# Start-up schedule of the Scalar and Vector engines reworked: chunk 2's first layer-norm statistics moved to ScalarE, and the evacuations, gates and output adds of the first units reordered

A Trainium2 kernel in raw Bass, reviewed for correctness before it was run.

## The reference

~~~python
import numpy as np
import jax
import jax.numpy as jnp
def _softmax(x, axis=-1):
    return jax.nn.softmax(x, axis=axis)
def _gelu(x):
    return jax.nn.gelu(x, approximate=True)
def _silu(x):
    return jax.nn.silu(x)
def _sigmoid(x):
    return jax.nn.sigmoid(x)
def _layernorm(x, axis=-1, eps=1e-05):
    m = jnp.mean(x, axis=axis, keepdims=True)
    v = jnp.var(x, axis=axis, keepdims=True)
    return (x - m) / jnp.sqrt(v + eps)
def _scatter_add(tgt, idx, src, axis=0):
    return tgt.at[idx].add(src)
def _segment_sum(src, seg, n):
    return jax.ops.segment_sum(src, seg, n)
kernel_name = 'mk_adaln_d1_jaxref_r2_c5599c'
def setup_inputs(seed: int=0):
    np.random.seed(seed)
    _w = jnp.asarray
    def _L0_attn_setup():
        import jax, jax.numpy as jnp
        import numpy as np
        DT = 0.01
        OMEGA_MAX = 100.0
        key = jax.random.key(seed)
        ks = jax.random.split(key, 7)
        B, T, D, M = (4, 2048, 512, 64)
        N = 2 * M
        u = jax.random.normal(ks[0], (B, T, D), dtype=jnp.float32)
        W_omega = jax.random.normal(ks[1], (M, D), dtype=jnp.float32) * 0.02
        b_omega = jnp.ones((M,), dtype=jnp.float32)
        W_zeta = jax.random.normal(ks[2], (M, D), dtype=jnp.float32) * 0.02
        b_zeta = jnp.zeros((M,), dtype=jnp.float32)
        W_B = jax.random.normal(ks[3], (N, D), dtype=jnp.float32) * (0.1 / np.sqrt(D))
        b_B = jnp.zeros((N,), dtype=jnp.float32)
        C = jax.random.normal(ks[4], (D, N), dtype=jnp.float32) * 0.01
        D_mat = jax.random.normal(ks[5], (D, D), dtype=jnp.float32) * 0.01
        return dict(u=u, W_omega=W_omega, b_omega=b_omega, W_zeta=W_zeta, b_zeta=b_zeta, W_B=W_B, b_B=b_B, C=C, D_mat=D_mat)
    _L0_attn_in = _L0_attn_setup()
    def _L0_ffn_setup():
        import jax, jax.numpy as jnp
        import numpy as np
        DIM = 512
        def _reference_tuple_inner(x, W_r, W_k, W_v, mu_r, mu_k):
            B, T, C = x.shape
            x_prev = jnp.concatenate([jnp.zeros((B, 1, C), x.dtype), x[:, :-1, :]], axis=1)
            xr = mu_r * x + (1.0 - mu_r) * x_prev
            xk = mu_k * x + (1.0 - mu_k) * x_prev
            r = jax.nn.sigmoid(jnp.einsum('btc,dc->btd', xr, W_r))
            k = jnp.einsum('btc,dc->btd', xk, W_k)
            k_act = jnp.square(jax.nn.relu(k))
            out = r * jnp.einsum('btc,dc->btd', k_act, W_v)
            new_state = x[:, -1, :]
            return (out, new_state)
        key = jax.random.key(seed)
        ks = jax.random.split(key, 6)
        B, T, C = (8, 1024, DIM)
        x = jax.random.normal(ks[0], (B, T, C), dtype=jnp.float32)
        s = 1.0 / np.sqrt(C)
        W_r = jax.random.uniform(ks[1], (C, C), jnp.float32, -s, s)
        W_k = jax.random.uniform(ks[2], (C, C), jnp.float32, -s, s)
        W_v = jax.random.uniform(ks[3], (C, C), jnp.float32, -s, s)
        mu_r = jax.random.uniform(ks[4], (C,), jnp.float32)
        mu_k = jax.random.uniform(ks[5], (C,), jnp.float32)
        return {'x': x, 'W_r': W_r, 'W_k': W_k, 'W_v': W_v, 'mu_r': mu_r, 'mu_k': mu_k}
    _L0_ffn_in = _L0_ffn_setup()
    _L0_c = _w((lambda *s: np.random.randn(*s).astype(np.float32) * 0.05)(4, 512))
    _L0_wmod = _w((lambda *s: np.random.randn(*s).astype(np.float32) * 0.05)(512, 6 * 512) * 512 ** (-0.5))
    _d = {'L0_attn_u': _L0_attn_in['u'], 'L0_attn_W_omega': _L0_attn_in['W_omega'], 'L0_attn_b_omega': _L0_attn_in['b_omega'], 'L0_attn_W_zeta': _L0_attn_in['W_zeta'], 'L0_attn_b_zeta': _L0_attn_in['b_zeta'], 'L0_attn_W_B': _L0_attn_in['W_B'], 'L0_attn_b_B': _L0_attn_in['b_B'], 'L0_attn_C': _L0_attn_in['C'], 'L0_attn_D_mat': _L0_attn_in['D_mat'], 'L0_ffn_W_r': _L0_ffn_in['W_r'], 'L0_ffn_W_k': _L0_ffn_in['W_k'], 'L0_ffn_W_v': _L0_ffn_in['W_v'], 'L0_ffn_mu_r': _L0_ffn_in['mu_r'], 'L0_ffn_mu_k': _L0_ffn_in['mu_k'], 'L0_c': _L0_c, 'L0_wmod': _L0_wmod}
    _x0 = _d['L0_attn_u']
    _d['L0_attn_u'] = jax.random.normal(jax.random.fold_in(jax.random.key(seed), 1), (4, 2048, 512), dtype=_x0.dtype)
    del _x0
    return _d
def reference(L0_attn_u, L0_attn_W_omega, L0_attn_b_omega, L0_attn_W_zeta, L0_attn_b_zeta, L0_attn_W_B, L0_attn_b_B, L0_attn_C, L0_attn_D_mat, L0_ffn_W_r, L0_ffn_W_k, L0_ffn_W_v, L0_ffn_mu_r, L0_ffn_mu_k, L0_c, L0_wmod):
    def _L0_attn_ref(u, W_omega, b_omega, W_zeta, b_zeta, W_B, b_B, C, D_mat):
        import jax, jax.numpy as jnp
        import numpy as np
        DT = 0.01
        OMEGA_MAX = 100.0
        B, T, D = u.shape
        M = W_omega.shape[0]
        omega = jax.nn.softplus(jnp.einsum('btd,md->btm', u, W_omega) + b_omega)
        omega = jnp.clip(omega, 0.0001, OMEGA_MAX)
        zeta = jax.nn.sigmoid(jnp.einsum('btd,md->btm', u, W_zeta) + b_zeta)
        A = omega * omega
        S = 1.0 / (1.0 + DT * DT * A)
        d = 1.0 - zeta
        F = jnp.einsum('btd,nd->btn', u, W_B) + b_B
        def step(x, inp):
            A_t, S_t, d_t, F_t = inp
            z = x[:, :M]
            y = x[:, M:]
            z_new = d_t * (S_t * z - DT * A_t * S_t * y)
            y_new = d_t * (DT * S_t * z + S_t * y)
            x_new = jnp.concatenate([z_new, y_new], axis=-1) + F_t
            return (x_new, x_new)
        x0 = jnp.zeros((B, 2 * M), dtype=u.dtype)
        tm = lambda a: jnp.swapaxes(a, 0, 1)
        _, xs = jax.lax.scan(step, x0, (tm(A), tm(S), tm(d), tm(F)))
        xs = jnp.swapaxes(xs, 0, 1)
        y = jnp.einsum('btn,dn->btd', xs, C) + jnp.einsum('bte,de->btd', u, D_mat)
        return y
    def _L0_ffn_ref(x, W_r, W_k, W_v, mu_r, mu_k):
        import jax, jax.numpy as jnp
        import numpy as np
        DIM = 512
        def _reference_tuple_inner(x, W_r, W_k, W_v, mu_r, mu_k):
            B, T, C = x.shape
            x_prev = jnp.concatenate([jnp.zeros((B, 1, C), x.dtype), x[:, :-1, :]], axis=1)
            xr = mu_r * x + (1.0 - mu_r) * x_prev
            xk = mu_k * x + (1.0 - mu_k) * x_prev
            r = jax.nn.sigmoid(jnp.einsum('btc,dc->btd', xr, W_r))
            k = jnp.einsum('btc,dc->btd', xk, W_k)
            k_act = jnp.square(jax.nn.relu(k))
            out = r * jnp.einsum('btc,dc->btd', k_act, W_v)
            new_state = x[:, -1, :]
            return (out, new_state)
        return _reference_tuple_inner(x, W_r, W_k, W_v, mu_r, mu_k)[0]
    x = L0_attn_u
    mod = (_silu(L0_c) @ L0_wmod).reshape(L0_c.shape[0], 6, 1, -1)
    sa, ca, ga, sb, cb, gb = (mod[:, 0], mod[:, 1], mod[:, 2], mod[:, 3], mod[:, 4], mod[:, 5])
    ga = (2 * (ga >= 0) - 1) * jnp.maximum(jnp.abs(ga), 0.25)
    gb = (2 * (gb >= 0) - 1) * jnp.maximum(jnp.abs(gb), 0.25)
    h = _layernorm(x, axis=-1) * (1 + ca) + sa
    x = x + ga * _L0_attn_ref(h, L0_attn_W_omega, L0_attn_b_omega, L0_attn_W_zeta, L0_attn_b_zeta, L0_attn_W_B, L0_attn_b_B, L0_attn_C, L0_attn_D_mat)
    h = _layernorm(x, axis=-1) * (1 + cb) + sb
    x = x + gb * _L0_ffn_ref(h, L0_ffn_W_r, L0_ffn_W_k, L0_ffn_W_v, L0_ffn_mu_r, L0_ffn_mu_k)
    return x
_drawn_inputs = setup_inputs
def setup_inputs(seed=0):
    import zlib
    import numpy as np
    out = dict(_drawn_inputs(seed))
    spreads = {'L0_attn_b_omega': (1.0, 0.6), 'L0_attn_b_zeta': (0.0, 0.8), 'L0_attn_b_B': (0.0, 0.8)}
    factors = {'L0_attn_W_omega': 8.0,
     'L0_attn_W_zeta': 8.0,
     'L0_attn_W_B': 8.0,
     'L0_attn_C': 8.0,
     'L0_ffn_W_r': 8.0,
     'L0_ffn_W_k': 3.042,
     'L0_ffn_W_v': 2.768,
     'L0_ffn_mu_r': 8.0,
     'L0_ffn_mu_k': 5.032}
    for name, (base, spread) in spreads.items():
        noise = np.random.default_rng([zlib.crc32(name.encode()), seed]).standard_normal(out[name].shape)
        drawn = base * np.exp(spread * noise) if base else spread * noise
        out[name] = jnp.asarray(drawn.astype(out[name].dtype))
    for name, factor in factors.items():
        out[name] = (out[name] * factor).astype(out[name].dtype)
    return out
~~~

## The kernel before

This version passed the check below.

Parts that the change does not touch are left out, as marked.

~~~python
from contextlib import ExitStack
import numpy as np
import concourse.bass as bass
from concourse import mybir
F32 = mybir.dt.float32
F32R = mybir.dt.float32r
ALU = mybir.AluOpType
ACT = mybir.ActivationFunctionType
B, T, D, M = 4, 2048, 512, 64
P = 128
KC = D // P
CHUNK, UNIT, HALF = 512, 256, 256
CPB = T // CHUNK
UPB = T // UNIT
NCHUNK, NUNIT = B * CPB, B * UPB
TPU, TPC = UNIT // P, CHUNK // P
TOP = 4
DT, OMEGA_MIN, OMEGA_MAX, EPS, GATE_MIN = 0.01, 1e-4, 100.0, 1e-5, 0.25
EXP_CAP = 1e30
A_K, A_R, B_K, B_R, FIRST_K, FIRST_R, SHIFT, NTAB = 0, 4, 8, 12, 16, 20, 24, 28
STEP_ZETA, STEP_OMEGA, STEP_RECIPROCAL = 1, 3, 5
STEP_PREFIX = STEP_RECIPROCAL + 11 + 4 * (TOP - 1) + 5 * ((HALF >> TOP).bit_length() - 1)
STEP_ROOTS = STEP_PREFIX + 6
STEPS = STEP_ROOTS + 2 * (TOP - 1) + 5
EDGES = 2 + 3 * (UPB - 1)
ACT_LN1 = (1, 3, 4)
LAST = ((0, slice(0, D)), (1, slice(0, D // 2)), (1, slice(D // 2, D)))
WARM = (20, 8)
def build(nc, d):
    ctx = ExitStack()
    with ctx:
        def sb(name, shape, dt=F32):
            return ctx.enter_context(nc.sbuf_tensor(name, shape, dt))
        def sem(name):
            return ctx.enter_context(nc.semaphore(name))
        proj = [sb(f"proj_{n}", [P, KC, 256], F32R) for n in ("hi", "lo")]
        wd = [sb(f"wd_{n}", [P, KC, D], F32R) for n in ("hi", "lo")]
        wc = [sb(f"wc_{n}", [P, D], F32R) for n in ("hi", "lo")]
        wk = [sb(f"wk_{n}", [P, KC, D], F32R) for n in ("hi", "lo")]
        wr = [sb(f"wr_{n}", [P, KC, D], F32R) for n in ("hi", "lo")]
        wv = [sb(f"wv_{n}", [P, KC, D], F32R) for n in ("hi", "lo")]
        ident = sb("ident", [P, P])
        scan_bias = sb("scan_bias", [P, 4])
        y_bias = sb("y_bias", [P, 1])
        mu = sb("mu", [P, 2, KC])
        one_minus_mu = sb("one_minus_mu", [P, 2, KC])
        silu_c = sb("silu_c", [P, KC, B])
        c_in = sb("c_in", [P, KC, B])
        warm = sb("warm", [P, 512], mybir.dt.bfloat16)
        tab_h = sb("tab_h", [P, B, 2 * KC])
        tab_m = sb("tab_m", [P, B, NTAB])
        cb1 = sb("cb1", [P, B, KC])
        cur_h = sb("cur_h", [P, 2 * KC])
        cur_m = sb("cur_m", [P, NTAB])
        gate_a = sb("gate_a", [P, D])
        gate_b = sb("gate_b", [P, D])
        minus_half = sb("minus_half", [P, TPC])
        x_in = sb("x_in", [P, TPC, D])
        gate_cols = sb("gate_cols", [P, 3, 2, B * D // P])
        sum1 = sb("sum1", [P, TPC])
        norm_bias1 = sb("norm_bias1", [P, TPC])
        neg_mean1 = sb("neg_mean1", [P, TPC])
        sq1 = sb("sq1", [P, TPC])
        var1 = sb("var1", [P, TPC])
        bn_parts = sb("bn_parts", [P, TPC, 6])
        bn = sb("bn", [P, TPC, 2])
        square_out1 = sb("square_out1", [P, 2, D], mybir.dt.bfloat16)
        square_out2 = sb("square_out2", [P, 2, D], mybir.dt.bfloat16)
        rstd1 = sb("rstd1", [P, TPC])
        h_full = sb("h_full", [P, KC, CHUNK])
        h = [[sb(f"h_{n}{i}", [P, KC, CHUNK], F32R) for n in ("hi", "lo")] for i in range(2)]
        x2 = sb("x2", [P, 4, TPU, D])
        sum2 = sb("sum2", [P, 2, TPU])
        neg_mean2 = sb("neg_mean2", [P, 2, TPU])
        sq2 = sb("sq2", [P, 2, TPU])
        var2 = sb("var2", [P, 2, TPU])
        rstd2 = sb("rstd2", [P, 2, TPU])
# ... lines 78 to 80 left out
        with nc.sbuf_tensor("stage_mix", [P, 2, KC, D], F32) as stage_mix:
            pass
        mixs = [[sb(f"mix_{n}_{w}", [P, KC, UNIT], F32R) for w in ("hi", "lo")] for n in "kr"]
        with nc.sbuf_tensor("stage_kk", [P, KC, D], F32) as stage_kk:
            pass
        kks = [sb(f"kk_{m}", [P, KC, UNIT], F32R) for m in ("hi", "lo")]
        with nc.sbuf_tensor("stage_out", [P, KC, D], F32) as stage_out:
# ... lines 88 to 103 left out
        xss = [sb(f"xs_{m}", [P, CHUNK], F32R) for m in ("hi", "lo")]
        x2_a, x2_b = (x2[:, i:i + 2].rearrange("p a t n -> p (a t) n") for i in (0, 2))
        mix_place = mix_full[:, :].rearrange("p a k t -> p (a k t)").rearrange("p (k n) -> p k n", k=KC)
        STAGE = {"sa": x2_a, "ca": x2_b, "proj": kk[:, :, :].rearrange("p a (c t) -> p (a c) t", c=2),
                 "wd": stage_out, "wc": xs, "ga": x2_a, "gb": mix_place, "cb": stage_mix[:, 1], "sb": mix_place,
                 "wk": stage_mix[:, 0], "wr": x2_b, "wv": stage_kk}
        def banks(name):
            return ctx.enter_context(nc.psum_tensor(name, [P, 2, 512], F32))
# ... lines 112 to 115 left out
        s_in = {what: sem(f"s_in_{what}") for what in STAGE}
        s_weight_hi = {what: sem(f"s_{what}_hi") for what in ("proj", "wc", "wd", "wk", "wr", "wv")}
        s_weight_lo = {what: sem(f"s_{what}_lo") for what in ("proj", "wc", "wd", "wk", "wr", "wv")}
        s_mod = {what: sem(f"s_mod_{what}") for what in ("sa", "ca", "sb", "cb", "ga", "gb")}
        s_row_of = {what: sem(f"s_row_{what}") for what in ("sa", "ca", "sb", "cb")}
# ... lines 121 to 187 left out
        ROW = {"sa": f0_rows[:, 0, :], "ca": f0_rows[:, 1, :], "cb": f0_rows[:, 1, :], "sb": rt[0:B, 0, :]}
        MOD_PART = {"sa": 0, "ca": 1, "ga": 2, "sb": 3, "cb": 4, "gb": 5}
        WEIGHTS = {"proj": proj, "wd": wd, "wc": wc, "wk": wk, "wr": wr, "wv": wv}
# ... lines 191 to 194 left out
        def _(sp):
            def x0_half(i):
                sp.dma_start(x_in[:, 2 * i:2 * i + 2, :], x_rows[0][:, 2 * i:2 * i + 2, :]).then_inc(s_x0[i], 16)
            def mod_in(what):
                sp.dma_start(STAGE[what][:, :, :], mod_piece(MOD_PART[what])).then_inc(s_in[what], 16)
# ... lines 200 to 215 left out
            sp.wait_ge(s_t1, KC)
            sp.dma_start(x_in[:, :, :], x_rows[1]).then_inc(s_xin, 16)
            mod_in("cb")
            sp.wait_ge(s_mod["gb"], 1)
# ... lines 220 to 227 left out
            for u in range(2):
                sp.dma_start(x2[:, u], x_units[u]).then_inc(s_x2in[u], 16)
            sp.wait_ge(s_rows, 32)
            for g in range(2):
# ... lines 232 to 239 left out
            sp.wait_ge(s_t1, 2 * KC)
            sp.dma_start(x_in[:, :, :], x_rows[2]).then_inc(s_xin, 16)
            sp.wait_ge(s_weight_hi["wr"], 1)
            sp.wait_ge(s_weight_lo["wr"], 1)
            sp.dma_start(x2[:, 2], x_units[2]).then_inc(s_x2in[2], 16)
            sp.wait_ge(s_t1, 3 * KC)
            sp.dma_start(x_in[:, :, :], x_rows[3]).then_inc(s_xin, 16)
            sp.sem_inc(s_stored, 16)
            for u in range(NUNIT):
# ... lines 249 to 252 left out
                if u + 3 < NUNIT:
                    sp.wait_ge(s_stored, u * 16 + 16)
                    sp.dma_start(x2[:, (u + 3) % 4], x_units[u + 3]).then_inc(s_x2in[(u + 3) % 4], 16)
                if s % 2 == 1 and u // 2 + 4 < NCHUNK:
                    q = u // 2 + 4
                    sp.wait_ge(s_t1, q * KC)
                    sp.dma_start(x_in[:, :, :], x_rows[q]).then_inc(s_xin, 16)
                if u + 1 == NUNIT:
                    for n, (i, cols) in enumerate(LAST):
                        sp.wait_ge(s_out, u * TPU + TPU + n + 1)
                        sp.dma_start(out_units[u][:, i, cols], x2[:, u % 4, i, cols]).then_inc(s_stored, 16)
                    break
                sp.wait_ge(s_out, u * TPU + 2 * TPU)
                sp.dma_start(out_units[u], x2[:, u % 4]).then_inc(s_stored, 16)
                if s + 1 == UPB and b + 1 < B:
                    sp.dma_start(gate_b[:, :], rows[1, b + 1:b + 2, :].partition_broadcast(P)).then_inc(s_gate_b, 16)
            sp.wait_ge(s_stored, 16 * (NUNIT + len(LAST)))
        @block.tensor
        def _(pe):
# ... lines 272 to 288 left out
            def projections(q):
# ... lines 290 to 292 left out
                for m in range(2):
                    product(ps_pt[:, m, :],
                            [[proj[w][:, k, m * P:(m + 1) * P] for k in range(KC)] for w in range(2)],
                            [[h_q[w][:, k, :] for k in range(KC)] for w in range(2)]).then_inc(s_p, 1)
            def h_part(u, banks, tiles=range(TPU)):
                h_q, at = h[(u // 2) % 2], (u % 2) * UNIT
                for i in tiles:
                    t = slice(at + i * P, at + (i + 1) * P)
                    product(banks[:, i, :], [[h_q[w][:, k, t] for k in range(KC)] for w in range(2)],
                            [[wd[w][:, k, :] for k in range(KC)] for w in range(2)], acc1=False)
            def states_part(u, banks, tiles=range(TPU)):
                for i in tiles:
                    t = slice((u % 2) * UNIT + i * P, (u % 2) * UNIT + (i + 1) * P)
                    product(banks[:, i, :], [[xss[w][:, t]] for w in range(2)],
                            [[wc[w][:, :]] for w in range(2)], acc0=False).then_inc(s_cd, 1)
            def t2_blocks(u):
                pe.wait_ge(s_xn2, u * TPU + TPU)
                for k in range(KC):
# ... lines 311 to 314 left out
                    mm.then_inc(s_t2, 1)
            def keep_busy(bank, count):
                for _ in range(count):
                    pe.matmul(bank, warm[:, 0:P], warm[:, :], start=True, stop=True)
# ... lines 319 to 412 left out
            def v_piece(out, i, cols):
                product(out,
                        [[kks[w][:, k, i * P:(i + 1) * P] for k in range(KC)] for w in range(2)],
                        [[wv[w][:, k, cols] for k in range(KC)] for w in range(2)]).then_inc(s_v, 1)
            def v_product(u):
                pe.wait_ge(s_kk_hi, u * 2 + 2)
                pe.wait_ge(s_kk_lo, u * 2 + 2)
                if u == 0:
                    pe.wait_ge(s_weight_lo["wv"], 1)
                if u == NUNIT - 1:
                    for n, (i, cols) in enumerate(LAST):
# ... lines 424 to 472 left out
                k_product(u)
                if u + 1 < NUNIT:
                    transposed_mixes_in(u + 1)
                if u % 2 == 0:
                    if q + 2 < NCHUNK:
                        projections(q + 2)
                    r_product(u)
                    if u + 2 < NUNIT:
                        cd_product(u + 2)
                else:
                    if u + 2 < NUNIT:
                        cd_product(u + 2)
                    if q + 3 < NCHUNK:
                        t1_first_half(q + 3)
                    r_product(u, ps_kr if u + 1 < NUNIT else ps_tv)
                    if q + 3 < NCHUNK:
                        rest_transposed_in(q + 3)
                v_product(u)
        @block.scalar
        def _(act):
            def sums1(q):
                act.wait_ge(s_xin, q * 16)
                for i in range(TPC):
                    act.activation(x_in[:, i, :], x_in[:, i, :], ACT.Identity, accum_out=sum1[:, i:i + 1])\
                       .then_inc(s_sum1, 1)
                act.wait_ge(s_sum1, (ACT_LN1.index(q) + 1) * TPC)
                act.activation(neg_mean1[:, :], sum1[:, :], ACT.Identity, scale=-1.0 / D).then_inc(s_mean1, 1)
            def squares(x, neg_mean, scratch, out, count, s_sq):
                for i in range(out.shape[1]):
                    if count + i >= 2:
                        act.wait_ge(s_sq, count + i - 1)
                    act.activation(scratch[:, i % 2, :], x[:, i, :], ACT.Square, bias=neg_mean[:, i:i + 1],
                                   accum_out=out[:, i:i + 1]).then_inc(s_sq, 1)
            def squares1(q):
                act.wait_ge(s_mean1, q + 1)
                squares(x_in, neg_mean1, square_out1, sq1, q * TPC, s_sq1)
            def statistics2(u):
                act.wait_ge(s_x2, u * TPU + TPU)
                act.activation(neg_mean2[:, u % 2, :], sum2[:, u % 2, :], ACT.Identity, scale=-1.0 / D)\
                   .then_inc(s_mean2, 1)
                act.wait_ge(s_mean2, u + 1)
                squares(x2[:, u % 4], neg_mean2[:, u % 2], square_out2, sq2[:, u % 2], u * TPU, s_sq2)
            def normalise1(q, tiles=range(TPC)):
                act.wait_ge(s_norm_bias1, q + 1)
                for i in tiles:
                    mm = act.activation(x_in[:, i, :], x_in[:, i, :], ACT.Identity, bias=norm_bias1[:, i:i + 1],
                                        scale=rstd1[:, i:i + 1])
                mm.then_inc(s_xn1, 1)
            def h_blocks(q, ks):
                if q % CPB == 0:
                    act.wait_ge(s_cur_h, q // CPB + 1)
                if q:
                    act.wait_ge(s_h_lo, q * KC)
                for k in ks:
                    act.wait_ge(s_t1, q * KC + k + 1)
                    src = ps_tv if q == 1 and k >= 2 else ps_pt
                    act.activation(h_full[:, k, :], src[:, k % 2, :], ACT.Identity,
                                   bias=cur_h[:, KC + k:KC + k + 1], scale=cur_h[:, k:k + 1]).then_inc(s_h, 1)
            def h_high(q, ks):
                if q >= 2:
                    act.wait_ge(s_cd, q * TPC - TPC)
                for k in ks:
                    if q == 0 and k >= 2:
                        act.wait_ge(s_h_rest, k - 1)
                    else:
                        act.wait_ge(s_h, h_done(q, k))
                    act.activation(h[q % 2][0][:, k, :], h_full[:, k, :], ACT.Identity).then_inc(s_h_hi, 1)
            def angles_first():
                lower, upper = slice(0, M), slice(M, 2 * M)
                halves = [(slice(n * M, n * M + M), slice(n * HALF, (n + 1) * HALF)) for n in range(2)]
                act.wait_ge(s_p, 1)
                for to, cols in halves:
                    mm = act.activation(om_exp[to, :], ps_pt[lower, 0, cols], ACT.Abs, bias=scan_bias[lower, 0:1])
                mm.then_inc(s_abs, 1)
                for to, cols in halves:
                    act.activation(ze[to, :], ps_pt[upper, 0, cols], ACT.Exp, bias=scan_bias[upper, 1:2])
                act.wait_ge(s_abs, 1)
                act.activation(om_exp[:, :], om_exp[:, :], ACT.Exp, scale=-1.0).then_inc(s_wexp, 1)
                for to, cols in halves:
                    mm = act.activation(om_pos[to, :], ps_pt[lower, 0, cols], ACT.Relu, bias=scan_bias[lower, 0:1])
                mm.then_inc(s_pev, 1)
                act.wait_ge(s_wexp, 1)
                act.activation(om_exp[:, :], om_exp[:, :], ACT.Ln, bias=1.0).then_inc(s_softln, 1)
            lower, upper = slice(0, M), slice(M, 2 * M)
            halves = [(slice(n * M, n * M + M), slice(n * HALF, (n + 1) * HALF)) for n in range(2)]
            def omega_out(q):
                act.wait_ge(s_rec, (q - 1) * STEPS + STEP_RECIPROCAL)
                act.wait_ge(s_p, q * 2 + 1)
                for to, cols in halves:
                    act.activation(om_pos[to, :], ps_pt[lower, 0, cols], ACT.Relu, bias=scan_bias[lower, 0:1])
                    act.activation(om_exp[to, :], ps_pt[lower, 0, cols], ACT.Abs, bias=scan_bias[lower, 0:1])
            def zeta_and_b_out(q):
                for to, cols in halves:
                    act.activation(ze[to, :], ps_pt[upper, 0, cols], ACT.Exp, bias=scan_bias[upper, 1:2])
                act.wait_ge(s_p, q * 2 + 2)
                if q == 1:
                    act.wait_ge(s_cols["cb"], 1)
                for to, cols in halves:
                    act.activation(f0[to, q % 2, 0, :], ps_pt[lower, 1, cols], ACT.Identity,
                                   bias=scan_bias[lower, 2:3])
                    mm = act.activation(f0[to, q % 2, 1, :], ps_pt[upper, 1, cols], ACT.Identity,
                                        bias=y_bias[upper, :], scale=1.0 / DT)
                mm.then_inc(s_pev, 1)
            def projections_out(q):
                omega_out(q)
                zeta_and_b_out(q)
            def softplus_parts(q):
                act.wait_ge(s_pev, q + 1)
                act.activation(om_exp[:, :], om_exp[:, :], ACT.Exp, scale=-1.0).then_inc(s_wexp, 1)
                act.wait_ge(s_wexp, q + 1)
                act.activation(om_exp[:, :], om_exp[:, :], ACT.Ln, bias=1.0).then_inc(s_softln, 1)
            def squared_angle(q):
                act.wait_ge(s_rec, q * STEPS + STEP_OMEGA)
                act.activation(hh[:, :], om_pos[:, :], ACT.Square, scale=DT).then_inc(s_hh, 1)
            def states_out_first():
                for half in range(2):
                    frm, cols = slice(half * M, half * M + M), slice(half * HALF, (half + 1) * HALF)
                    if half == 0:
                        act.wait_ge(s_rec, STEPS)
                        act.wait_ge(s_weight_lo["wc"], 1)
                    act.activation(xs[0:M, cols], state[frm, 0, 1:HALF + 1], ACT.Identity)
                    act.activation(xs[M:2 * M, cols], state[frm, 1, 1:HALF + 1], ACT.Identity, scale=DT)\
                       .then_inc((s_xs_first, s_xs)[half], 1)
                    act.wait_ge((s_xs_first, s_xs)[half], 1)
                    act.activation(xss[0][:, cols], xs[:, cols], ACT.Identity)\
                       .then_inc((s_xs_first_hi, s_xs_hi)[half], 1)
            def states_out(q):
                act.wait_ge(s_rec, q * STEPS + STEPS)
                if q:
                    act.wait_ge(s_xs_lo, q)
                for half in range(2):
                    frm, cols = slice(half * M, half * M + M), slice(half * HALF, (half + 1) * HALF)
                    act.activation(xs[0:M, cols], state[frm, 0, 1:HALF + 1], ACT.Identity)
                    mm = act.activation(xs[M:2 * M, cols], state[frm, 1, 1:HALF + 1], ACT.Identity, scale=DT)
                mm.then_inc(s_xs, 1)
                if q:
                    act.wait_ge(s_cd, q * TPC)
                act.wait_ge(s_xs, q + 1)
                act.activation(xss[0][:, :], xs[:, :], ACT.Identity).then_inc(s_xs_hi, 1)
# ... lines 612 to 643 left out
            def relu_squared(u):
# ... lines 645 to 649 left out
                else:
                    act.wait_ge(s_weight_lo["wv"], 1)
                for i in range(2):
                    act.wait_ge(s_kk, u * 2 + i + 1)
                    act.activation(kks[0][:, 2 * i:2 * i + 2, :], kk[:, i, :].rearrange("p (c t) -> p c t", c=2),
                                   ACT.Identity).then_inc(s_kk_hi, 1)
            def tanh(u):
                act.wait_ge(s_out, u * TPU + TPU)
                src = ps_kr if u + 1 < NUNIT else ps_tv
                for i in range(TPU):
                    act.wait_ge(s_r, u * TPU + i + 1)
                    act.activation(rt[:, i, :], src[:, i, :], ACT.Tanh, scale=0.5).then_inc(s_rt, 1)
            def weight_high(what):
                act.wait_ge(s_in[what], 48 if what == "proj" else 16)
                hi = WEIGHTS[what][0]
# ... lines 665 to 680 left out
            act.sem_inc(s_rt, TPU)
            act.wait_ge(s_c, 16)
            act.activation(silu_c[:, :, :], c_in[:, :, :], ACT.Exp, scale=-1.0).then_inc(s_silu, 1)
            act.wait_ge(s_const, 48)
            act.activation(y_bias[:, :], scan_bias[:, 3:4], ACT.Identity, scale=1.0 / DT).then_inc(s_y_bias, 1)
            mod_row_out("sa", ps_tv[0:B, 0, :])
            normalise1(0, (0, 1))
            weight_high("proj")
            mod_row_out("ca", ps_tv[0:B, 1, :])
            h_blocks(0, (0, 1))
            h_high(0, range(KC))
            weight_high("wd")
            row_out("gb", ps_tv[0:B, 1, :], kk[0:B, 1, :])
            weight_high("wc")
            angles_first()
            squared_angle(0)
            row_out("ga", ps_tv[0:B, 0, :], kk[0:B, 0, :])
            sums1(1)
            mod_row_out("cb", ps_kr[0:B, 0, :])
            squares1(1)
            weight_high("wk")
            normalise1(1)
            weight_high("wr")
            mod_row_out("sb", ps_kr[0:B, 1, :])
            h_blocks(1, range(KC))
            h_high(1, range(KC))
            states_out_first()
            weight_high("wv")
            statistics2(0)
            omega_out(1)
            shifted(0)
            mix_high(0, 0)
            statistics2(1)
            mix_high(0, 1)
            zeta_and_b_out(1)
            relu(0)
            shifted(1)
            relu_squared(0)
            softplus_parts(1)
            normalise1(2)
            squared_angle(1)
            mix_high(1, 0)
            tanh(0)
            h_blocks(2, (0, 1))
            mix_high(1, 1)
            h_high(2, (0, 1))
            relu(1)
            h_blocks(2, (2, 3))
            h_high(2, (2, 3))
            relu_squared(1)
            sums1(3)
            squares1(3)
            projections_out(2)
            softplus_parts(2)
            states_out(1)
            squared_angle(2)
            tanh(1)
            normalise1(3)
            statistics2(2)
            h_blocks(3, (0, 1))
            shifted(2)
            mix_high(2, 0)
            h_high(3, (0, 1))
            mix_high(2, 1)
            h_blocks(3, (2, 3))
            h_high(3, (2, 3))
            statistics2(3)
            for u in range(2, NUNIT):
                q = u // 2
                next_mix, next_cd, next_t1 = u + 1 < NUNIT, u + 2 < NUNIT, q + 3 < NCHUNK
                relu(u)
                if next_mix:
                    shifted(u + 1)
                if u % 2 == 0:
                    relu_squared(u)
                    if next_mix:
                        mix_high(u + 1, 0)
                    if q + 3 in ACT_LN1:
                        sums1(q + 3)
                        squares1(q + 3)
                    if next_cd:
                        states_out(q + 1)
                    tanh(u)
                    if next_mix:
                        mix_high(u + 1, 1)
                    if q + 2 < NCHUNK:
# ... lines 767 to 769 left out
                    if next_cd:
                        statistics2(u + 2)
                    if next_t1:
                        normalise1(q + 3)
                else:
                    relu_squared(u)
# ... lines 776 to 780 left out
                    if next_cd:
                        statistics2(u + 2)
                    if next_mix:
                        mix_high(u + 1, 1)
                    tanh(u)
                    if next_t1:
                        h_blocks(q + 3, (2, 3))
                        h_high(q + 3, (2, 3))
        @block.vector
        def _(dve):
# ... lines 791 to 870 left out
            def normalise2(u):
                dve.wait_ge(s_rstd2, u + 1)
                for i in range(TPU):
                    dve.tensor_scalar(xn2[:, i, :], x2[:, u % 4, i, :], neg_mean2[:, u % 2, i:i + 1],
                                      rstd2[:, u % 2, i:i + 1], ALU.add, ALU.mult).then_inc(s_xn2, 1)
                    yield
            def statistics1(q):
                dve.wait_ge(s_xin, q * 16)
                dve.wait_ge(s_norm_bias1, q)
                done = (q - sum(c < q for c in ACT_LN1)) * TPC
                for i in range(TPC):
                    dve.bn_stats(bn_parts[:, i, :], x_in[:, i, :]).then_inc(s_bn, 1)
                    yield
                for i in range(TPC):
                    dve.wait_ge(s_bn, done + i + 1)
                    dve.bn_aggr(bn[:, i, :], bn_parts[:, i, :]).then_inc(s_sq1, 1)
                    yield
                dve.wait_ge(s_sq1, q * TPC + TPC)
                dve.tensor_scalar(neg_mean1[:, :], bn[:, :, 0], -1.0, None, ALU.mult).then_inc(s_mean1, 1)
                yield
            def gated_tanh(u):
# ... lines 892 to 898 left out
            def read_out(u):
                for i in range(TPU):
# ... lines 901 to 904 left out
                    yield
            def add_out(u):
                for i in range(TPU):
                    dve.wait_ge(s_rv, u * TPU + TPU + i + 1)
                    dve.tensor_tensor(x2[:, u % 4, i, :], x2[:, u % 4, i, :], rt[:, i, :], ALU.add).then_inc(s_out, 1)
                    yield
            def last_out():
                u = NUNIT - 1
                for n, (i, cols) in enumerate(LAST):
# ... lines 914 to 917 left out
                    dve.tensor_tensor(x2[:, u % 4, i, cols], x2[:, u % 4, i, cols], rt[:, i, cols], ALU.add)\
                       .then_inc(s_out, 1)
            def tmp(t, *shape):
                n = int(np.prod(shape))
                if len(shape) == 3:
# ... lines 923 to 1081 left out
            def run(*steps):
                for g in steps:
                    for _ in g:
                        pass
            def take(steps, count):
                for _ in range(count):
                    next(steps, None)
            def beside(steps, main, per):
                for _ in main:
                    take(steps, per)
# ... lines 1092 to 1147 left out
            def weight_low(what):
# ... lines 1149 to 1153 left out
                else:
                    low(lo[:, :, :], src[:, :, :], hi[:, :, :], s_weight_lo[what])
            for i in range(TPC):
                dve.wait_ge(s_x0[i // 2], 16)
                dve.bn_stats(bn_parts[:, i, :], x_in[:, i, :]).then_inc(s_bn, 1)
            for i in range(TPC):
                dve.wait_ge(s_bn, i + 1)
                dve.bn_aggr(bn[:, i, :], bn_parts[:, i, :]).then_inc(s_sq1, 1)
            dve.wait_ge(s_sq1, TPC)
            dve.tensor_scalar(neg_mean1[:, :], bn[:, :, 0], -1.0, None, ALU.mult).then_inc(s_mean1, 1)
            dve.wait_ge(s_mean1, 1)
            dve.wait_ge(s_rstd1, 1)
            for i in (2, 3):
                mm = dve.tensor_scalar(x_in[:, i, :], x_in[:, i, :], neg_mean1[:, i:i + 1], rstd1[:, i:i + 1],
                                       ALU.add, ALU.mult)
            mm.then_inc(s_xn1_rest, 1)
# ... lines 1170 to 1188 left out
                mm = dve.tensor_scalar(f0[to, 0, 1, :], ps_pt[M:2 * M, 1, cols], 1.0 / DT, y_bias[M:2 * M, :],
                                       ALU.mult, ALU.add)
            mm.then_inc(s_f0, 1)
            dve.wait_ge(s_f0, 1)
            rec, later = recurrence(0), recurrence(1)
            take(rec, 38)
            beside(rec, gates(), 3)
            run(rec)
            for half, s_hi, s_lo in ((0, s_xs_first_hi, s_xs_first_lo), (1, s_xs_hi, s_xs_lo)):
                run(h_low(1, (2 * half, 2 * half + 1)))
                cols = slice(half * HALF, (half + 1) * HALF)
                dve.wait_ge(s_hi, 1)
                low(xss[1][:, cols], xs[:, cols], xss[0][:, cols], s_lo)
            run(residual(0))
            run(mixer_table())
            half_low("wk", 0)
            run(normalise2(0))
            half_low("wk", 1)
            first_residual = residual(1, ps_kr, rt)
            take(first_residual, 2)
            run(mixes(0))
            run(mix_low(0, 0))
            run(first_residual)
            weight_low("wr")
            run(mix_low(0, 1))
            run(normalise2(1))
            weight_low("wv")
            run(statistics1(2))
            run(mixes(1))
            run(k_low(0))
            take(later, 12)
            run(mix_low(1, 0))
            take(later, 7)
            beside(later, gated_tanh(0), 1)
            run(mix_low(1, 1))
            beside(later, read_out(0), 1)
            beside(later, h_low(2, (0, 1)), 1)
            take(later, 4)
            beside(later, h_low(2, (2, 3)), 1)
            beside(later, add_out(0), 1)
            beside(later, k_low(1), 2)
            run(later)
            later = recurrence(2)
            take(later, 3)
            run(states_low(1))
            run(residual(2))
            run(gated_tanh(1))
            run(read_out(1))
            run(normalise2(2))
            take(later, 5)
            run(mixes(2))
            run(mix_low(2, 0))
            beside(later, residual(3), 1)
            beside(later, add_out(1), 1)
            run(mix_low(2, 1))
            beside(later, h_low(3, (0, 1)), 1)
            run(normalise2(3))
            beside(later, h_low(3, (2, 3)), 1)
            rec = later
            for u in range(2, NUNIT):
                q, b, s = u // 2, u // UPB, u % UPB
                next_mix, next_cd, next_t1 = u + 1 < NUNIT, u + 2 < NUNIT, q + 3 < NCHUNK
                if s + 1 == UPB and next_mix:
                    new_columns(b + 1, tab_m, cur_m, s_cur_m)
                if u % 2 == 0:
                    if u > 2:
                        beside(rec, read_out(u - 1), 2)
                        beside(rec, add_out(u - 1), 2)
                    if next_t1 and q + 3 not in ACT_LN1:
                        beside(rec, statistics1(q + 3), 1)
                    elif not next_t1:
                        run(rec)
                    if next_mix:
                        beside(rec, mixes(u + 1), 1)
                    beside(rec, k_low(u), 2)
                    run(rec)
                    rec = recurrence(q + 2) if q + 2 < NCHUNK else iter(())
# ... lines 1266 to 1270 left out
                    if next_mix:
                        run(mix_low(u + 1, 1))
                    take(rec, 1)
                    if next_cd:
                        run(residual(u + 2))
                    take(rec, 2)
                    out_of_banks = read_out(u)
                    take(out_of_banks, 1)
                    take(rec, 2)
                    run(out_of_banks)
                    if next_cd:
                        beside(rec, normalise2(u + 2), 1)
                    take(rec, 4)
                else:
                    if s // 2 + 3 == CPB and next_t1:
                        new_columns(b + 1, tab_h, cur_h, s_cur_h)
                    beside(rec, add_out(u - 1), 2)
                    if next_mix:
                        beside(rec, mixes(u + 1), 1)
                    if next_cd:
                        beside(rec, residual(u + 2), 1)
                    beside(rec, k_low(u), 1)
                    if next_mix:
                        run(mix_low(u + 1, 0))
                    if next_t1:
                        beside(rec, h_low(q + 3, (0, 1)), 1)
                    if next_mix:
                        run(mix_low(u + 1, 1))
                    if next_cd:
                        beside(rec, normalise2(u + 2), 1)
                    beside(rec, gated_tanh(u), 1)
                    if next_t1:
                        beside(rec, h_low(q + 3, (2, 3)), 1)
            last_out()
        @block.gpsimd
        def _(pool):
            def rstd_of(sq, var, rstd, index, s_sq, s_var, s_rstd):
                n = sq.shape[1]
                pool.wait_ge(s_sq, index * n + n)
                pool.tensor_scalar(var[:, :], sq[:, :], 1.0 / D, EPS, ALU.mult, ALU.add).then_inc(s_var, 1)
                pool.wait_ge(s_var, index + 1)
                pool.tensor_tensor(rstd[:, :], var[:, :], minus_half[:, 0:n], ALU.pow).then_inc(s_rstd, 1)
            def rstd1_of(q):
                if q in ACT_LN1:
                    rstd_of(sq1, var1, rstd1, q, s_sq1, s_var1, s_rstd1)
                else:
                    pool.wait_ge(s_sq1, q * TPC + TPC)
                    pool.tensor_scalar(var1[:, :], bn[:, :, 1], 1.0, EPS, ALU.mult, ALU.add).then_inc(s_var1, 1)
                    pool.wait_ge(s_var1, q + 1)
                    pool.tensor_tensor(rstd1[:, :], var1[:, :], minus_half[:, :], ALU.pow).then_inc(s_rstd1, 1)
                pool.wait_ge(s_rstd1, q + 1)
                pool.wait_ge(s_mean1, q + 1)
                pool.tensor_tensor(norm_bias1[:, :], neg_mean1[:, :], rstd1[:, :], ALU.mult).then_inc(s_norm_bias1, 1)
            def rstd2_of(u):
                rstd_of(sq2[:, u % 2], var2[:, u % 2], rstd2[:, u % 2], u, s_sq2, s_var2, s_rstd2)
            pool.memset(minus_half[:, :], -0.5).then_inc(s_pool_const, 1)
            pool.wait_ge(s_pool_const, 1)
# ... lines 1328 to 1341 left out
def kernel(**inputs):
# ... lines 1343 to 1349 left out
    arrays = {
# ... lines 1351 to 1353 left out
        "scan_bias": np.ascontiguousarray(np.stack(
            [np.tile(v, 2) for v in (a("attn_b_omega"), a("attn_b_zeta"), b_b[:M], b_b[M:])], axis=1)),
# ... lines 1356 to 1364 left out
    dram = {k: nc.dram_tensor(f"in_{k}", v.shape, F32, kind="ExternalInput").ap() for k, v in arrays.items()}
    dram["gate_rows"] = nc.dram_tensor("gate_rows", [2, B, D], F32, kind="Internal").ap()
    dram["out"] = nc.dram_tensor("out", [B * T, D], F32, kind="ExternalOutput").ap()
# ... lines 1368 to 1371 left out
~~~

## The change

The change takes load off VectorE during the pipeline's start. Chunk 2's first layer-norm statistics move to ScalarE by adding 2 to `ACT_LN1`, with `squares1` split into two halves that interleave with the mix work. The zeta and B evacuations are separated so that `relu(0)` can free its banks sooner. `states_out(1)` and `tanh(1)` are pulled ahead of `projections_out(2)`, and VectorE's add of unit 0's output moves off the path to `recurrence(1)`'s end.

~~~diff
--- before.py
+++ after.py
@@ -22,9 +22,9 @@
 STEP_PREFIX = STEP_RECIPROCAL + 11 + 4 * (TOP - 1) + 5 * ((HALF >> TOP).bit_length() - 1)
 STEP_ROOTS = STEP_PREFIX + 6
 STEPS = STEP_ROOTS + 2 * (TOP - 1) + 5
 EDGES = 2 + 3 * (UPB - 1)
-ACT_LN1 = (1, 3, 4)
+ACT_LN1 = (1, 2, 3, 4)
 LAST = ((0, slice(0, D)), (1, slice(0, D // 2)), (1, slice(D // 2, D)))
 WARM = (20, 8)
 def build(nc, d):
     ctx = ExitStack()
@@ -496,23 +496,23 @@
                     act.activation(x_in[:, i, :], x_in[:, i, :], ACT.Identity, accum_out=sum1[:, i:i + 1])\
                        .then_inc(s_sum1, 1)
                 act.wait_ge(s_sum1, (ACT_LN1.index(q) + 1) * TPC)
                 act.activation(neg_mean1[:, :], sum1[:, :], ACT.Identity, scale=-1.0 / D).then_inc(s_mean1, 1)
-            def squares(x, neg_mean, scratch, out, count, s_sq):
-                for i in range(out.shape[1]):
+            def squares(x, neg_mean, scratch, out, count, s_sq, tiles):
+                for i in tiles:
                     if count + i >= 2:
                         act.wait_ge(s_sq, count + i - 1)
                     act.activation(scratch[:, i % 2, :], x[:, i, :], ACT.Square, bias=neg_mean[:, i:i + 1],
                                    accum_out=out[:, i:i + 1]).then_inc(s_sq, 1)
-            def squares1(q):
+            def squares1(q, tiles=range(TPC)):
                 act.wait_ge(s_mean1, q + 1)
-                squares(x_in, neg_mean1, square_out1, sq1, q * TPC, s_sq1)
+                squares(x_in, neg_mean1, square_out1, sq1, q * TPC, s_sq1, tiles)
             def statistics2(u):
                 act.wait_ge(s_x2, u * TPU + TPU)
                 act.activation(neg_mean2[:, u % 2, :], sum2[:, u % 2, :], ACT.Identity, scale=-1.0 / D)\
                    .then_inc(s_mean2, 1)
                 act.wait_ge(s_mean2, u + 1)
-                squares(x2[:, u % 4], neg_mean2[:, u % 2], square_out2, sq2[:, u % 2], u * TPU, s_sq2)
+                squares(x2[:, u % 4], neg_mean2[:, u % 2], square_out2, sq2[:, u % 2], u * TPU, s_sq2, range(TPU))
             def normalise1(q, tiles=range(TPC)):
                 act.wait_ge(s_norm_bias1, q + 1)
                 for i in tiles:
                     mm = act.activation(x_in[:, i, :], x_in[:, i, :], ACT.Identity, bias=norm_bias1[:, i:i + 1],
@@ -560,11 +560,12 @@
                 act.wait_ge(s_p, q * 2 + 1)
                 for to, cols in halves:
                     act.activation(om_pos[to, :], ps_pt[lower, 0, cols], ACT.Relu, bias=scan_bias[lower, 0:1])
                     act.activation(om_exp[to, :], ps_pt[lower, 0, cols], ACT.Abs, bias=scan_bias[lower, 0:1])
-            def zeta_and_b_out(q):
+            def zeta_out(q):
                 for to, cols in halves:
                     act.activation(ze[to, :], ps_pt[upper, 0, cols], ACT.Exp, bias=scan_bias[upper, 1:2])
+            def b_out(q):
                 act.wait_ge(s_p, q * 2 + 2)
                 if q == 1:
                     act.wait_ge(s_cols["cb"], 1)
                 for to, cols in halves:
@@ -574,9 +575,10 @@
                                         bias=y_bias[upper, :], scale=1.0 / DT)
                 mm.then_inc(s_pev, 1)
             def projections_out(q):
                 omega_out(q)
-                zeta_and_b_out(q)
+                zeta_out(q)
+                b_out(q)
             def softplus_parts(q):
                 act.wait_ge(s_pev, q + 1)
                 act.activation(om_exp[:, :], om_exp[:, :], ACT.Exp, scale=-1.0).then_inc(s_wexp, 1)
                 act.wait_ge(s_wexp, q + 1)
@@ -704,17 +706,21 @@
             mod_row_out("sb", ps_kr[0:B, 1, :])
             h_blocks(1, range(KC))
             h_high(1, range(KC))
             states_out_first()
-            weight_high("wv")
+            sums1(2)
             statistics2(0)
             omega_out(1)
+            squares1(2, (0, 1))
             shifted(0)
             mix_high(0, 0)
+            squares1(2, (2, 3))
+            weight_high("wv")
             statistics2(1)
             mix_high(0, 1)
-            zeta_and_b_out(1)
+            zeta_out(1)
             relu(0)
+            b_out(1)
             shifted(1)
             relu_squared(0)
             softplus_parts(1)
             normalise1(2)
@@ -729,15 +735,15 @@
             h_high(2, (2, 3))
             relu_squared(1)
             sums1(3)
             squares1(3)
+            states_out(1)
+            tanh(1)
             projections_out(2)
+            statistics2(2)
+            normalise1(3)
             softplus_parts(2)
-            states_out(1)
             squared_angle(2)
-            tanh(1)
-            normalise1(3)
-            statistics2(2)
             h_blocks(3, (0, 1))
             shifted(2)
             mix_high(2, 0)
             h_high(3, (0, 1))
@@ -1212,9 +1218,8 @@
             weight_low("wr")
             run(mix_low(0, 1))
             run(normalise2(1))
             weight_low("wv")
-            run(statistics1(2))
             run(mixes(1))
             run(k_low(0))
             take(later, 12)
             run(mix_low(1, 0))
@@ -1224,19 +1229,18 @@
             beside(later, read_out(0), 1)
             beside(later, h_low(2, (0, 1)), 1)
             take(later, 4)
             beside(later, h_low(2, (2, 3)), 1)
-            beside(later, add_out(0), 1)
             beside(later, k_low(1), 2)
             run(later)
             later = recurrence(2)
-            take(later, 3)
             run(states_low(1))
             run(residual(2))
             run(gated_tanh(1))
             run(read_out(1))
+            run(add_out(0))
             run(normalise2(2))
-            take(later, 5)
+            take(later, 8)
             run(mixes(2))
             run(mix_low(2, 0))
             beside(later, residual(3), 1)
             beside(later, add_out(1), 1)
~~~

## The check

The check is the build for the chip, then a run in the instruction-level simulator with its race detector on. The run must end, and the outputs must be finite and agree with the reference within bounds. The ways it can end:

A. it passes
B. a data race: two accesses to the same memory (SBUF, PSUM or DRAM) that nothing orders, a PSUM bank conflict among them
C. a semaphore race: a wait that different increments can meet, or an increment or clear that is not ordered with a wait and can change what the wait sees
D. deadlock or hang: instructions wait on each other for ever, whether the build finds the cycle, the simulator stops, or the run times out
E. NaN or inf turns up in an output or on the way
F. wrong values: finite, but they differ from the reference by more than the check allows
G. a read of memory that was never written or still holds another tile's data, or an access out of bounds
H. the build refuses the kernel: no space, an operand or instruction that the hardware rules do not allow, or a check of the builder such as low-precision accumulation
I. the chip stops the program with an error

## The review, before the run

**Chunk 2 statistics on ScalarE.** `sums1(2)` waits for `s_xin` at 32, the second counted load into `x_in`. SP issues that load after `s_t1` reaches 2*KC. ScalarE has already seen that value in `h_blocks(1, range(KC))`.
- `s_sum1`: the indices in `(1, 2, 3, 4)` give waits of 4, 8, 12 and 16, which match four increments per call.
- `s_sq1` still gains four per chunk, so `rstd_of` waits for 12 at q=2 and gets it.
- `s_bn`: `done` for q=5 becomes (5-4)*4 = 4, which matches the four increments left from chunk 0.
- `sum1`, `neg_mean1` and `sq1` are rewritten only after `normalise1(1)` waited for `s_norm_bias1` at 2, so GpSimd's reads have finished.
- The scratch wait `count + i - 1` is unchanged by the `tiles` argument. At q=2, i=2 it is 9, which is correct.

**GpSimd order.** The old VectorE program ran `normalise2(1)` before `statistics1(2)`, so `rstd2_of(1)` must precede `rstd1_of(2)`. ScalarE now supplies both inputs before `normalise1(2)`. Swapping `statistics2(2)` with `normalise1(3)` is likewise harmless.

**Split of zeta and B.** `s_pev` is still incremented by the last B activation, after `omega_out` and `zeta_out` in the same queue. `relu(0)` now precedes `b_out(1)`. That would hang if PE waited for `s_pev` at 2 before `k_product(0)`. The next writer of `ps_pt` is t1 of chunk 2, which needs `normalise1(2)`, and that already followed `relu(0)`. This looks safe.

**`tanh(1)` ahead of `projections_out(2)`.** t1 of chunk 3 needs `normalise1(3)`, which was already behind `tanh(1)`. PE therefore should not need `s_pev` at 3 before `r_product(1)`.

**`rt` and `s_out`.** This is the place that deserves the least trust. `rt` has one copy, `[:, i, :]` for two tiles. For each unit it goes through `tanh(u)`, `gated_tanh(u)`, `read_out(u)` and `add_out(u)`. Reuse is guarded on ScalarE by `act.wait_ge(s_out, u * TPU + TPU)` in `tanh`.

The starting value of `s_out` follows from SP.
- The final stores wait for up to 31*2 + 2 + 3 = 67.
- The adds supply 31*2 + 3 = 65, so the seed must be at least 2.
- The store of unit 0 waits for 4 and must not pass before both adds of unit 0, so the seed is at most 2.

The seed is therefore 2, and `tanh(1)`, waiting for 4, needs both increments of `add_out(0)`.

The old VectorE order placed `beside(later, add_out(0), 1)` before `run(gated_tanh(1))`. The new order is `run(gated_tanh(1))`, `run(read_out(1))`, `run(add_out(0))`. `gated_tanh(1)` consumes `tanh(1)`'s result, so it must wait for `s_rt` beyond the value that `tanh(0)` leaves. That value is 2 from `act.sem_inc(s_rt, TPU)` plus 2, so 4. Its body is not shown, but the earlier version could not have been ordered without this wait.

The cycle is as follows.
- VectorE stops at `gated_tanh(1)` until `tanh(1)` increments `s_rt`.
- ScalarE stops in `tanh(1)` at `s_out` ≥ 4, with `s_out` at 2.
- The two missing increments are in `add_out(0)`, behind `gated_tanh(1)` in VectorE's in-order queue.

No other engine increments `s_out`. SP waits for the same 4 before storing unit 0. In the steady loop `add_out(u - 1)` always comes before `gated_tanh(u)`, so only the start-up sequence breaks the rule. Dropping the wait would not help, because `tanh(1)` would then overwrite the `rt` that `add_out(0)` still has to read.

The stages before this point (`states_out(1)`, `states_low(1)`, `residual(2)`) have their inputs, so the run should reach this place and stop.

Chances: A 3%, B 3%, C 1%, D 91%, E 0.5%, F 1%, G 0.3%, H 0.1%, I 0.1%.

Forecast: D.

## The result

The version deadlocked.

~~~text
DeadlockException: Deadlock detected!
simulate(): machine quiescent with 13 timeline(s) still parked — deadlock:
  core 0 I-103: parked on SemWait { wait: SyncWait { sync_type: semaphore, id: 216, ant_name: Some("s_out"), wait_mode: sem_ge_imm, wait_value: Some(4), wait_reg: None }, receive_overhead_ns: 0 }
  core 0 I-12485: parked on SemWait { wait: SyncWait { sync_type: semaphore, id: 194, ant_name: Some("s_sq2"), wait_mode: sem_ge_imm, wait_value: Some(6), wait_reg: None }, receive_overhead_ns: 35 }
  core 0 I-12487: parked on DeviceAcquire { device: Engine { engine: Pool, component: WAIT_STAGE }, role: OTHER, parts: DeviceParts { mask: 65535, mode: 0 } }
  core 0 I-12489: parked on DeviceAcquire { device: Engine { engine: Pool, component: WAIT_STAGE }, role: OTHER, parts: DeviceParts { mask: 65535, mode: 0 } }
  core 0 I-12491: parked on DeviceAcquire { device: Engine { engine: Pool, component: WAIT_STAGE }, role: OTHER, parts: DeviceParts { mask: 65535, mode: 0 } }
  core 0 I-12493: parked on DeviceAcquire { device: Engine { engine: Pool, component: WAIT_STAGE }, role: OTHER, parts: DeviceParts { mask: 65535, mode: 0 } }
  core 0 I-12495: parked on DeviceAcquire { device: Engine { engine: Pool, component: WAIT_STAGE }, role: OTHER, parts: DeviceParts { mask: 65535, mode: 0 } }
  core 0 I-12497: parked on DeviceAcquire { device: Engine { engine: Pool, component: WAIT_STAGE }, role: OTHER, parts: DeviceParts { mask: 65535, mode: 0 } }
  core 0 I-6112: parked on SemWait { wait: SyncWait { sync_type: semaphore, id: 216, ant_name: Some("s_out"), wait_mode: sem_ge_imm, wait_value: Some(4), wait_reg: None }, receive_overhead_ns: 4 }
  core 0 I-812: parked on SemWait { wait: SyncWait { sync_type: semaphore, id: 171, ant_name: Some("s_xn1"), wait_mode: sem_ge_imm, wait_value: Some(4), wait_reg: None }, receive_overhead_ns: 12 }
  core 0 I-8752: parked on SemWait { wait: SyncWait { sync_type: semaphore, id: 213, ant_name: Some("s_rt"), wait_mode: sem_ge_imm, wait_value: Some(5), wait_reg: None }, receive_overhead_ns: 7 }
  core 0 I-8754: parked on DeviceAcquire { device: Engine { engine: DVE, component: WAIT_STAGE }, role: OTHER, parts: DeviceParts { mask: 65535, mode: 0 } }
  core 0 I-8756: parked on DeviceAcquire { device: Engine { engine: DVE, component: WAIT_STAGE }, role: OTHER, parts: DeviceParts { mask: 65535, mode: 0 } }
  Core 0: DVE waits for ACT, ACT waits for DVE.
[cut]
~~~

## The repair

A later version passed the same check. Against the failing version:

~~~diff
--- before.py
+++ after.py
@@ -1227,23 +1227,23 @@
             beside(later, gated_tanh(0), 1)
             run(mix_low(1, 1))
             beside(later, read_out(0), 1)
             beside(later, h_low(2, (0, 1)), 1)
             take(later, 4)
             beside(later, h_low(2, (2, 3)), 1)
             beside(later, k_low(1), 2)
             run(later)
             later = recurrence(2)
+            run(add_out(0))
             run(states_low(1))
             run(residual(2))
             run(gated_tanh(1))
             run(read_out(1))
-            run(add_out(0))
             run(normalise2(2))
             take(later, 8)
             run(mixes(2))
             run(mix_low(2, 0))
             beside(later, residual(3), 1)
             beside(later, add_out(1), 1)
             run(mix_low(2, 1))
             beside(later, h_low(3, (0, 1)), 1)
             run(normalise2(3))
~~~

## Which parts matter

Each of these was run through the same check:

- only the part of the repair at lines 1236 to 1236 (from `run(states_low(1))`) of the failing version: failed with a data race ("RaceCondition: Single-core race (core 0) / READ(x2) without proper synchronization with prior op WRITE(x2) that updates s_x2in0 to 32, but this READ only waited on s_x2in0 >= 16. The prior op is SDMA packets on HWDGE queue of SP (qSPDynamicHW) engines 0,1,2,3,4,5,6,7,8,9,10,11,12,13,14,15 (#36 on engine 0). / Prior Instruction I-105 :  SP DMACopy wait:S[s_stored]>=32 out=[dt.float32@x2_set:[[4096, 128], [512, 2], [1, 512]]] in=[dt.float32@in_x_set+524288:[[512, 128], [65536, 2], [1, 512]]] queue=qSPDynamicHW mode=Copy oob_is_err=True cce_op=AluOpType.byp")
- only the part of the repair at lines 1240 to 1240 (from `run(add_out(0))`) of the failing version: deadlocked, as before

## Why

**The fault.** It lies in where `add_out(0)` stands in VectorE's program. The change removes `beside(later, add_out(0), 1)`, which stood before `run(later)`, and puts `run(add_out(0))` after `run(gated_tanh(1))` and `run(read_out(1))`. `run` and `beside` both drain their main generator, so every step of `gated_tanh(1)` is issued before the first step of `add_out(0)`.

**Code order.**
- VectorE: `gated_tanh(0)`, `read_out(0)`, `run(later)`, `states_low(1)`, `residual(2)`, `gated_tanh(1)`, `read_out(1)`, `add_out(0)`.
- ScalarE: `act.sem_inc(s_rt, TPU)`, then `tanh(0)`, later `states_out(1)`, then `tanh(1)`.

**The counts.**
- `s_rt` starts at 2 and `tanh(0)` adds 2, which makes 4. The fifth increment is the first of `tanh(1)`. The tool shows I-8752 parked on `s_rt` with value 5, and two DVE instructions queued behind it. That fits the first tile of `gated_tanh(1)`, whose body is not printed.
- `tanh(1)` begins with `act.wait_ge(s_out, u * TPU + TPU)`, which is 4 for u=1. The tool shows I-6112 parked on exactly that.
- The seed of `s_out` is not printed. The last store's wait of 67 against 65 adds, together with unit 0's store at 4, puts it at 2. The next two increments are those of `add_out(0)`.

So VectorE stops in `gated_tanh(1)` for `tanh(1)`. ScalarE stops in `tanh(1)` for `add_out(0)`, which is further down VectorE's queue. This is the tool's "DVE waits for ACT, ACT waits for DVE."

**The other parked instructions** follow from this cycle.
- I-103 also waits for `s_out` at 4, the value that `sp.wait_ge(s_out, u * TPU + 2 * TPU)` gives for unit 0.
- I-12485 waits for `s_sq2` at 6. That is `rstd2_of(2)`, fed by `statistics2(2)`, which stands after `tanh(1)` on ScalarE.
- I-812 waits for `s_xn1` at 4. The fourth increment is that of `normalise1(3)`, also behind `tanh(1)`.

**The repair** moves `run(add_out(0))` to before `run(states_low(1))`. Both increments of `s_out` now come before VectorE waits for `tanh(1)`. This cures the fault rather than silencing it. The wait in `tanh` stays, and it protects real data: `tanh(1)` overwrites the `rt` tiles that `add_out(0)` reads.

**The part runs** show that the insertion and the deletion are one move.
- With the deletion alone, `add_out(0)` is never issued, `s_out` stays below 4, and the run deadlocks as before.
- With the insertion alone, `add_out(0)` is issued twice and the deadlock gives way to a race on `x2`. I-105 waits for `s_stored` at 32 and reads the input at offset 524288 = 4 * 256 * 512, so it loads unit 4 into slot 0. The reported read had waited only for `s_x2in0` at 16, which fits the second `add_out(0)` touching slot 0 after unit 0 was stored. The reading instruction is not named in the text shown.

**Lines with no part in it.** These all remain in the version that passed:
- `ACT_LN1` and the split of `squares1`;
- the split into `zeta_out` and `b_out`;
- the reordering on ScalarE;
- the change of the `take` counts.

The place of `tanh(1)` among ScalarE's calls does not matter to the cycle, since `gated_tanh(1)` waits for it wherever it stands. That last point is not run on its own.

## On a chip

Yes, a chip would hang too: the cycle is made of semaphore waits in the program itself, and the Trainium skill's page "PSUM — Partial Sum Buffer" says that the ScalarE and VectorE queues are strict FIFO, so `add_out(0)` could not overtake `gated_tanh(1)`. The page "Debugging Trainium Hangs" lists an unsatisfiable set of semaphore waits as a cause of kernel hangs, and says that an execute that outlives its time limit comes back as `NRT_TIMEOUT` or as status 1204. No run on a chip is shown.

## The review in hindsight

The review forecast D and named the cycle that the tool reported. The deciding step was to derive the unprinted seed of `s_out` from both ends, the final store's wait of 67 against 65 adds and unit 0's store at 4. That made `tanh(1)`'s wait of 4 depend on both increments of `add_out(0)`.

It then set the two VectorE orders side by side and saw that `add_out(0)` had crossed `gated_tanh(1)`. The check against the steady loop, where "`add_out(u - 1)` always comes before `gated_tanh(u)`", confirmed that the start-up sequence was the exception.

The body of `gated_tanh` is not printed. The review inferred a wait on `s_rt` beyond 4, and the run showed a wait for 5. It also closed off the tempting escape of dropping the wait in `tanh`, because `rt` has only one copy. The changes it judged safe all stay in the version that passed.

## What to carry to other kernels

When a step is moved within one engine's in-order program, list the semaphores it increments and find every other engine that waits for them. Then check that the moved step does not now stand behind a wait for something those engines produce only afterwards. A hand-written start-up sequence should keep the order that the steady loop keeps for a single-copy buffer: here the old unit's last reader comes before the first wait for the new unit's writer. Moving a call means inserting it and deleting the old one: the insertion alone gave a data race, the deletion alone the same deadlock.
